# A change to a kernel

A Trainium2 kernel in raw Bass. Each change is traced through the code before it is run; then its result is given, and at the end why.

## The inputs

From the reference program:

~~~python
kernel_name = 'mk_gnn_ffn_d2_gnn_r16_1f936d'
~~~

The reference program's inputs, by name, type and shape:

~~~text
x: float32 [625, 512]
src: int32 [20000]
dst: int32 [20000]
L0_gnn_W_conv: float32 [512, 128]
L0_gnn_b_conv: float32 [128]
L0_gnn_W_lin: float32 [128, 512]
L0_gnn_b_lin: float32 [512]
L0_ffn_Wa: float32 [3, 160, 160]
L0_ffn_ba: float32 [3, 160]
L0_ffn_Ws: float32 [3, 160, 160]
L0_ffn_bs: float32 [3, 160]
L1_gnn_W: float32 [3, 512, 512]
L1_gnn_b: float32 [3, 512]
L1_ffn_Wr: float32 [15, 512]
L1_ffn_br: float32 [15]
L1_ffn_W1: float32 [16, 512, 2048]
L1_ffn_b1: float32 [16, 2048]
L1_ffn_W2: float32 [16, 2048, 512]
L1_ffn_b2: float32 [16, 512]
~~~

## The kernel

This version passes the check below. Parts that the changes do not touch are left out, as marked.

~~~python
from contextlib import ExitStack
import numpy as np
import concourse.bass as bass
from concourse import mybir
F32 = mybir.dt.float32
BF16 = mybir.dt.bfloat16
F16 = mybir.dt.float16
I32 = mybir.dt.int32
U32 = mybir.dt.uint32
ALU = mybir.AluOpType
ACT = mybir.ActivationFunctionType
AX = mybir.AxisListType
N_NODES, DIM, N_EDGES = 625, 512, 20000
NCH = 5
NC = N_NODES // NCH
KD = DIM // 128
HALF = (N_NODES + 1) // 2
NPAD = 2 * HALF
HALVES = ((0, HALF), (HALF, N_NODES))
EPS = 1e-5
RING = 4
GROUP = RING * NC
EG = N_EDGES // GROUP
LAST = NC + 2
SW = NPAD + 2
DW = NC + 1
ACT_D = 3
GE = 160
GM, GT = 128, GE - 128
CASES = 4
NT = CASES + 1
NF = 5
RESULT = 100
FCOLS = 108
CHANGED = 162
NE, HID = 16, 2048
MH = HID // 128
SA, SB_ = 64, 32
ROWS = SA + SB_
FIXED = 4
LARGE = 10
MORE = (N_NODES - 1) // SA
MAX_PAIRS = NE // 2 + -(-MORE // 2)
TAB = 2 * MAX_PAIRS
ROUND = 12582912.0
EMPTY = 8192.0
def build(nc, x, src, dst, Wconv, bconv, Wlin, blin, Wa, ba, Ws, bs, Wg, bg, Wr, br, W1, b1, W2, b2, out):
    ctx = ExitStack()
    with ctx:
        ctx.enter_context(nc.allow_non_contiguous_dma(reason="small bias columns"))
        def sb(name, shape, dt=F32):
            return ctx.enter_context(nc.sbuf_tensor(name, shape, dt))
        def sem(name):
            return ctx.enter_context(nc.semaphore(name))
        w1_sb = [sb(f"w1_{b}", [128, KD, HID]) for b in range(2)]
        w2_sb = [sb(f"w2_{b}", [128, MH, DIM]) for b in range(2)]
        xs = sb("xs", [128, NCH, DIM])
        xn = sb("xn", [128, NCH, DIM])
        XT = sb("XT", [128, 4 * NPAD])
        H = sb("H", [128, NCH * DIM])
        FB = sb("FB", [128, 4 * NPAD])
        C = sb("C", [128, NCH, NPAD])
        G = sb("G", [128, KD * DIM])
# ... lines 64 to 89 left out
        P = ctx.enter_context(nc.psum_tensor("P", [128, 8, 512], F32))
        x_dram = nc.dram_tensor("normed_rows", [N_NODES, DIM], F32, kind="Internal").ap()
# ... lines 92 to 96 left out
        S = H[:, 0:RING * SW // 2].bitcast(BF16).rearrange("p (r n) -> p r n", r=RING)
        D = H[:, RING * SW // 2:RING * (SW + DW) // 2].bitcast(BF16).rearrange("p (r n) -> p r n", r=RING)
# ... lines 99 to 118 left out
        y3T = H[:, 2 * N_NODES:3 * N_NODES]
        stats2 = H[:, 2000:2000 + NCH * 12].rearrange("p (c s v) -> p c s v", c=NCH, s=2)
        feat = FB[0:NC, 0:NCH * GT].rearrange("p (c f) -> p c f", c=NCH)
        w3_T = G[:, 1792:1792 + NT * GT].rearrange("p (t n) -> p t n", t=NT)
        agg0 = H[:, 0:N_NODES]
        def ffn_features(layer, t):
            if t < CASES:
                return (FB if layer else XT)[:, t * N_NODES:(t + 1) * N_NODES]
            return H[:, layer * N_NODES:(layer + 1) * N_NODES]
        def ffn_group(g):
            layer, h, t = g // (2 * NT), g // NT % 2, g % NT
            return (layer, t) + HALVES[h]
        bg2_b = FB[:, 0:DIM]
        fold = FB[:, DIM:DIM + 16]
        lgT = FB[:, 640:640 + N_NODES]
        wr_nat = XT[0:15, 1280:1280 + DIM]
        h_sb = H[:, 0:3 * DIM].rearrange("p (t n) -> p t n", t=3)
        xT = [H[:, 1536 + b * KD * SA:1536 + (b + 1) * KD * SA].rearrange("p (k s) -> p k s", k=KD) for b in range(2)]
        xTB = H[:, 2048:2048 + KD * SB_].rearrange("p (k s) -> p k s", k=KD)
        hT = FB[:, 0:MH * SA].rearrange("p (m s) -> p m s", m=MH)
        hTB = FB[:, MH * SA:MH * ROWS].rearrange("p (m s) -> p m s", m=MH)
        y_sb = [xs[:, NCH - 1, b * 256:(b + 1) * 256] for b in range(2)]
        y_sbB = H[:, 2176:2304]
        sel = XT[:, 2048:2048 + NCH * SA].rearrange("p (c s) -> p c s", c=NCH)
        x_row = xn[:, NCH - 1, 0:256]
        x_rowB = xn[0:2 * SB_, NCH - 1, 256:512]
        w2_two = XT[:, 0:HID].rearrange("p (m n) -> p m n", m=4)
        maps = C[:, :, :].rearrange("p c n -> p (c n)")[:, HID:NCH * NPAD]
        in_tile, tok_tile = (maps[:, i * 140:i * 140 + (TAB + 2) * NCH].rearrange("p (t c) -> p t c", c=NCH) for i in range(2))
        slots = maps[:, 280:280 + NCH * SA].rearrange("p (c s) -> p c s", c=NCH)
        slotsB = maps[:, 600:600 + NCH * SB_].rearrange("p (c s) -> p c s", c=NCH)
        rows_f = maps[:, 760:760 + 3 * (TAB + 2)].rearrange("p (a t) -> p a t", a=3)
        rows_i = maps[:, 850:850 + 3 * (TAB + 2)].bitcast(I32).rearrange("p (a t) -> p a t", a=3)
        row_in, row_inB, row_outB, *row_out = (maps[:, 940 + i:941 + i].bitcast(I32) for i in range(5))
        row_inB = row_inB[0:2 * SB_, :]
        row_one = maps[:, 945:946].bitcast(I32)
        row_one_f = maps[:, 946:947]
        half_ofB = maps[:, 950:951]
        spos = maps[:, 955:955 + NCH]
        b1_nat = H[0:2 * NE, 0:HID // 2]
        b1T = FB[:, 1536:1536 + NE * (MH + 1)].rearrange("p (e m) -> p e m", e=NE)
        b1T_flat = FB[:, 1536:1536 + NE * (MH + 1)]
        bT = [FB[:, 1824 + b * (MH + 1):1824 + (b + 1) * (MH + 1)] for b in range(2)]
        w1_two = [G[:, 0:HID]] + [a[:, :, :].rearrange("p c n -> p (c n)")[:, 0:HID] for a in (C, xs, xn)]
        b2_rows = FB[:, 1900:1900 + DIM]
        part, half_of, quarter_of, part_t = (small[:, 756 + i:757 + i] for i in range(4))
        token = small[:, 721:721 + NCH]
        def sv(at, *dims):
            n = int(np.prod(dims))
            v = small[:, at:at + n]
            names = " ".join(f"d{i}" for i in range(len(dims)))
            if len(dims) > 1:
                v = v.rearrange(f"p ({names}) -> p {names}", **{f"d{i}": d for i, d in enumerate(dims)})
            return v
        leaf = sv(150, NCH, NE)
        keys = sv(716, NCH)
        oh16 = small[:, 230:230 + NCH * NE // 2].bitcast(BF16).rearrange("p (c e) -> p c e", e=NE)
        s_edges, s_x, s_wconv, s_blin, s_cols = (sem(n) for n in ("edges_in", "x_in", "wconv_in", "blin_in", "cols_in"))
        s_wlin, s_ffnw, s_win, s_gw, s_bg2 = (sem(n) for n in ("wlin_in", "ffnw_in", "win_in", "gnnw_in", "bg2_in"))
        s_w1 = [[sem(f"w1_in{b}_{j}") for j in range(2)] for b in range(2)]
        s_w2_two = sem("w2_in_tile2_quarter")
        s_w1_two, s_w2_end, s_w1q = sem("w1_in_tiles2_5"), sem("w2_in_end"), sem("tile0_w1_block_used")
        s_w2 = [[sem(f"w2_in{b}_{h}") for h in range(2)] for b in range(2)]
        s_iota, s_ident, s_rev, s_ones, s_loops, s_winz = (sem(n) for n in
            ("iota_ready", "ident_ready", "rev_ready", "ones_ready", "loops_ready", "win_cleared"))
        s_pool = sem("pool_chain")
        s_wz = sem("ffn_weights_cleared")
        s_dve = sem("dve_chain")
        s_var, s_std, s_ln = sem("var_ready"), sem("std_ready"), sem("layernorm_ready")
        s_tp, s_tpc = sem("transposed"), sem("transposed_copied")
        s_h0, s_h0c = sem("h0_ready"), sem("h0_copied")
        s_onehot, s_used, s_dhot = ([sem(f"{name}{t}") for t in range(NCH)] for name in ("onehot_ready", "onehot_used", "target_steps_ready"))
        s_er, s_mm, s_ecol, s_mmrow, s_range = (sem(n) for n in ("edge_floats", "group_min_max", "edge_columns", "min_max_rows", "ranges_ready"))
        s_stepi, s_unstep = sem("step_places"), sem("unstep_ready")
        s_blk, s_ahead = sem("block_counted"), sem("feature_columns_ready")
        s_cast = sem("edge_columns_copied")
        s_sq, s_deg, s_ct, s_turned, s_A = (sem(n) for n in
            ("sqrt_degree_ready", "degree_ready", "block_copied", "block_turned", "adjacency_ready"))
        s_agg0, s_agg0c, s_lin, s_x1 = sem("agg0_ready"), sem("agg0_copied"), sem("lin_ready"), sem("x1_ready")
        s_feat, s_fT, s_fTc, s_wmid, s_wmidc = (sem(n) for n in ("feat_ready", "featT", "featT_copied", "wmid_T", "wmid_copied"))
        s_fm, s_fd, s_fa, s_y3 = sem("ffn_mm"), sem("ffn_dve_copied"), sem("ffn_act_copied"), sem("ffn_out_ready")
        s_fz = sem("features_cleared")
        s_sel, s_selx, s_row1, s_idx1 = (sem(n) for n in ("tile0_selector_ready", "tile1_selector_ready", "tile1_tokens", "tile1_rows_known"))
        s_y3c, s_wint = sem("ffn_out_copied"), sem("win_tail_copied")
        s_xsum = sem("x1_plus_norm")
        s_gh, s_ghc, s_ga, s_gac, s_x3 = (sem(n) for n in ("gnn_h", "gnn_h_copied", "gnn_agg", "gnn_agg_copied", "x3_ready"))
        s_lg, s_oh, s_rank, s_table = (sem(n) for n in ("logits", "onehot16", "ranks", "table_ready"))
        s_wrz, s_fold, s_lgT, s_lgc = (sem(n) for n in ("router_cleared", "fold_ready", "logits_by_feature", "logits_copied"))
        s_b2, s_b1, s_b1T, s_b1Tc = (sem(n) for n in
            ("b2_in", "b1_in", "b1_transposed", "b1_copied"))
        s_b2z, s_xst, s_ost, s_slots, s_rows, s_idx = (sem(n) for n in
            ("b2_cleared", "normed_stored", "x3_stored", "slots_ready", "slot_rows", "row_numbers"))
        s_xr, s_xrB, s_rowB = sem("tile_rows_in"), sem("more_rows_in"), sem("more_cleared")
        s_yst, s_ystB = [sem(f"tile_out_stored{b}") for b in range(2)], sem("more_out_stored")
        s_ycpB, s_rin, s_held, s_yfree = sem("more_out_copied"), sem("row_numbers_picked"), sem("gpsimd_held"), sem("tile_out_free")
        s_xrow, s_xrowc = sem("tile0_rows"), sem("tile0_rows_copied")
        s_xT, s_xTc = sem("tile_transposed"), sem("tile_copied")
        s_h, s_hc, s_hT, s_gelu, s_l2 = (sem(n) for n in ("hidden_bank", "hidden_copied", "hidden_transposed", "gelu_done", "expert_out"))
        s_bTc, s_ycp, s_w1u = sem("tile_bias_copied"), sem("y_copied"), sem("w1_rows_used")
        s_xTB, s_xTBc, s_hB, s_hBc, s_hTB, s_geluB = (sem(n) for n in ("more_transposed",
            "more_copied", "more_hidden", "more_hidden_copied", "more_hidden_transposed", "more_gelu"))
        block = ctx.enter_context(nc.Block())
        ALL_CHUNKS = ((0, NCH),)
        LAST_CHUNKS = ((0, 3), (3, 4), (4, 5))
        def rows16(n):
            return ((0, n // 16 * 16), (n // 16 * 16, n))
        n_ffnw = [0]
        @block.sync
        def _(sp):
            for i, e in enumerate((src, dst)):
                sp.dma_start(ei[:, i, :], e.rearrange("(g e) -> g e", e=GROUP)).then_inc(s_edges, 16)
            xv = x.rearrange("(c p) d -> p c d", p=NC)
            for a, b in rows16(NC):
                sp.dma_start(xs[a:b, :, :], xv[a:b]).then_inc(s_x, 16)
            sp.dma_start(wconv, Wconv.rearrange("(k p) n -> p k n", p=128)).then_inc(s_wconv, 16)
            sp.wait_ge(s_wz, 1)
            sp.dma_start(bconv_c[:, :], bconv.rearrange("(p a) -> p a", a=1)).then_inc(s_cols, 16)
            for l in range(2):
                sp.dma_start(bg_c[:, l, :], bg[l, :].rearrange("(k p) -> p k", p=128)).then_inc(s_cols, 16)
            sp.dma_start(br_b[0:NC, :], br.rearrange("(a n) -> a n", a=1).to_broadcast([NC, 15])).then_inc(s_cols, 16)
            for q, (w, b) in enumerate(((Wa, ba), (Ws, bs))):
                loads = [(wnat[:, q, :], w[1, 0:GM, 0:GM]),
                         (wnat[:, 2, 2 * q * GT:2 * (q + 1) * GT].rearrange("p (s n) -> p s n", s=2),
# ... lines 242 to 265 left out
            for b in range(2):
# ... lines 267 to 269 left out
                for h in range(2):
                    sp.dma_start(w2_sb[b][:, 8 * h:8 * h + 8, :],
                                 W2[b, h * HID // 2:(h + 1) * HID // 2, :].rearrange("(p m) n -> p m n", p=128)).then_inc(s_w2[b][h], 16)
            sp.wait_ge(s_blk, NCH)
# ... lines 274 to 284 left out
            def w1_block(e, k):
                j, r = k // 2, k % 2
                return W1[e, j * 256:(j + 1) * 256, :].rearrange("(p r) n -> p r n", r=2)[:, r, :]
            def first_of_two(k):
                sp.dma_start(w1_two[k], w1_block(2, k)).then_inc(s_w1_two, 16)
            first_of_two(0)
            sp.wait_ge(s_b2z, 1)
# ... lines 292 to 295 left out
                    sp.dma_start(out[c * NC + a:c * NC + b, :], xs[a:b, c, :]).then_inc(s_ost, 16)
                sp.wait_ge(s_ln, 3 * NCH + c + 1)
                for a, b in rows16(NC):
                    sp.dma_start(x_dram[c * NC + a:c * NC + b, :], xn[a:b, c, :]).then_inc(s_xst, 16)
            sp.wait_ge(s_ga, 4 * KD + NCH)
            sp.dma_start(b1_nat, b1.rearrange("e (h n) -> (e h) n", h=2)).then_inc(s_b1, 16)
            first_of_two(1)
            sp.wait_ge(s_ost, 16 * 2 * NCH)
            first_of_two(2)
            sp.wait_ge(s_lgT, 2)
            sp.dma_start(w2_two, W2[2, 0:HID // 2, :].rearrange("(p m) n -> p m n", p=128)[:, 0:4, :]).then_inc(s_w2_two, 16)
            sp.wait_ge(s_xst, 16 * 2 * NCH)
            sp.wait_ge(s_xrow, 1)
            first_of_two(3)
            for k in range(KD):
                if k < KD - 1:
                    sp.wait_ge(s_w1q, k + 1)
                else:
                    sp.wait_ge(s_h, 2)
                sp.dma_start(w1_sb[0][:, k, :], w1_block(3, k)).then_inc(s_w1[0][k // 2], 16)
            sp.wait_ge(s_table, 1)
            load_end = sp.value_load(npairs_t[0:1, 1:2], min_val=NE // 2 - 2, max_val=MAX_PAIRS - 2)
            def expert(i):
                return sp.value_load(tab[0:1, bass.ds(i, 1)], min_val=0, max_val=NE - 1)
            e = expert(4)
            for k in range(KD):
                j, r = k // 2, k % 2
                if k < KD - 1:
                    sp.wait_ge(s_w1q, KD - 1 + k + 1)
                else:
                    sp.wait_ge(s_h, 4)
                sp.dma_start(w1_sb[1][:, k, :], W1[bass.ds(e, 1), j * 256:(j + 1) * 256, :].rearrange("a (p r) n -> p (a r) n", r=2)[:, r, :]).then_inc(s_w1[1][j], 16)
            for q in range(1, 4):
                h, r = q // 2, q % 2
                sp.wait_ge(s_l2, q + 1)
                sp.dma_start(w2_sb[0][:, 4 * q:4 * q + 4, :],
                             W2[2, h * HID // 2:(h + 1) * HID // 2, :].rearrange("(p m) n -> p m n", p=128)[:, 4 * r:4 * r + 4, :]).then_inc(s_w2[0][h], 16)
            def half_used(j, user):
                if j == 0:
                    sp.wait_ge(s_w1u, user)
                else:
                    sp.wait_ge(s_h, 2 * user + 2)
            def load_w1(i, b, user):
                e = expert(i)
                for j in range(2):
                    half_used(j, user)
                    sp.dma_start(w1_sb[b][:, 2 * j:2 * j + 2, :],
                                 W1[bass.ds(e, 1), j * 256:(j + 1) * 256, :].rearrange("a (p r) n -> p (a r) n", r=2)).then_inc(s_w1[b][j], 16)
            def load_w1_five():
                e = expert(5)
                for k in range(KD):
                    j, r = k // 2, k % 2
                    half_used(j, 2)
                    sp.dma_start(w1_two[k], W1[bass.ds(e, 1), j * 256:(j + 1) * 256, :].rearrange("a (p r) n -> p (a r) n", r=2)[:, r, :]).then_inc(s_w1_two, 16)
            def load_w2(i, b, end=False):
                e = expert(i)
                for h in range(2):
                    w = W2[bass.ds(e, 1), h * HID // 2:(h + 1) * HID // 2, :].rearrange("a (p m) n -> p (a m) n", p=128)
                    sp.wait_ge(s_l2, 4 * (i - 2) + 2 * h + 2)
                    if end and h == 1:
                        sp.dma_start(w2_sb[b][:, 8:12, :], w[:, 0:4, :]).then_inc(s_w2[b][1], 16)
                        sp.dma_start(w2_sb[b][:, 12:16, :], w[:, 4:8, :]).then_inc(s_w2_end, 16)
                    else:
                        sp.dma_start(w2_sb[b][:, 8 * h:8 * h + 8, :], w).then_inc(s_w2[b][h], 16)
            load_w2(3, 1)
            load_w1_five()
            load_w2(4, 0)
            load_w1(6, 0, user=3)
            load_w2(5, 1)
            load_w1(7, 1, user=4)
            load_w2(6, 0)
            load_w2(7, 1)
            with sp.Fori(3, load_end) as p:
                for b in range(2):
                    load_w1(2 * p + b + 2, b, user=2 * p + b)
                    load_w2(2 * p + b + 2, b)
            for b in range(2):
                load_w1(2 * load_end + b + 2, b, user=2 * load_end + b)
                load_w2(2 * load_end + b + 2, b, end=(b == 1))
        @block.gpsimd
        def _(pool):
            n = [0]
            def link(ins):
                n[0] += 1
                ins.then_inc(s_pool, 1)
                pool.wait_ge(s_pool, n[0])
            nc.gpsimd.iota(iota_i[:, :], pattern=[[1, NPAD]], base=0, channel_multiplier=0).then_inc(s_iota, 1)
            nc.gpsimd.iota(part_i, pattern=[[0, 1]], base=0, channel_multiplier=1)
            nc.gpsimd.iota(rev_i, pattern=[[0, NCH * 4], [-1, 16]], base=16, channel_multiplier=0).then_inc(s_rev, 1)
            nc.gpsimd.memset(wnat[:, 4, :], 0.0)
            nc.gpsimd.memset(b3_c[:, :], 0.0)
            nc.gpsimd.memset(w3_T, 0.0).then_inc(s_wz, 1)
            nc.gpsimd.memset(wr_T[:, :, :], 0.0).then_inc(s_wrz, 1)
            link(nc.gpsimd.memset(ident[:, :], 0.0))
            nc.gpsimd.affine_select(out=ident[:, :], in_=ident[:, :], compare_op=ALU.not_equal, fill=1.0, base=0,
                                    pattern=[[-1, 128]], channel_multiplier=1).then_inc(s_ident, 1)
            nc.gpsimd.iota(step_i, pattern=[[2 * NC, NCH], [2, DW]], base=-1, channel_multiplier=0).then_inc(s_stepi, 1)
            nc.gpsimd.memset(ones[:, :], 1.0).then_inc(s_ones, 1)
            link(nc.gpsimd.memset(ones16[:, :], 1.0))
            nc.gpsimd.affine_select(out=tri16[:, :], in_=ones16[:, :], compare_op=ALU.is_gt, fill=0.0, base=0,
                                    pattern=[[1, 128]], channel_multiplier=-1).then_inc(s_ones, 1)
            nc.gpsimd.memset(S[:, :, NPAD:SW], 1.0).then_inc(s_ones, 1)
            link(nc.gpsimd.memset(loops[:, :], 0.0))
            nc.gpsimd.affine_select(out=ident16, in_=ident16, compare_op=ALU.not_equal, fill=1.0, base=0,
                                    pattern=[[-1, NC]], channel_multiplier=1)
            link(nc.gpsimd.memset(step16, 2.0))
            nc.gpsimd.affine_select(out=step16, in_=step16, compare_op=ALU.is_ge, fill=0.0, base=0,
                                    pattern=[[-1, DW]], channel_multiplier=1).then_inc(s_loops, 1)
            link(nc.gpsimd.memset(unstep, 0.0))
            link(nc.gpsimd.affine_select(out=unstep, in_=unstep, compare_op=ALU.not_equal, fill=0.5, base=0,
                                         pattern=[[-1, NC]], channel_multiplier=1))
            nc.gpsimd.affine_select(out=unstep, in_=unstep, compare_op=ALU.not_equal, fill=-0.5, base=-1,
                                    pattern=[[-1, NC]], channel_multiplier=1).then_inc(s_unstep, 1)
            nc.gpsimd.memset(G[:, 1024:1024 + 4 * GE], 0.0).then_inc(s_winz, 1)
            pool.wait_ge(s_turned, NCH)
            nc.gpsimd.memset(feat, 0.0).then_inc(s_fz, 1)
            pool.wait_ge(s_ahead, 1)
            pool.wait_ge(s_feat, 1)
            for c in range(NCH):
                nc.gpsimd.tensor_scalar(xn[0:NC, c, FCOLS:DIM], xs[0:NC, c, FCOLS:DIM], mv[0:NC, c, 0:1], rstd[0:NC, c:c + 1],
                                        ALU.subtract, ALU.mult).then_inc(s_ln, 1)
            pool.wait_ge(s_ln, 2 * NCH)
            nc.gpsimd.tensor_tensor(xs[0:NC, :, :], xs[0:NC, :, :], xn[0:NC, :, :], ALU.add).then_inc(s_xsum, 1)
            pool.wait_ge(s_gh, NCH * 3)
            nc.gpsimd.memset(b2_rows, 0.0).then_inc(s_b2z, 1)
            def hold(sem, value):
                pool.wait_ge(sem, value)
                pool.sem_inc(s_held, 1)
            def pick(to, which, i, count):
                nc.gpsimd.tensor_copy(to, rows_i[0:to.shape[0], which, bass.ds(i, 1)]).then_inc(s_rin, 1)
                hold(s_rin, count)
            def gather(i, count):
                pick(row_in, 0, i, count)
                nc.gpsimd.indirect_dma_start(out=x_row, out_offset=None, in_=x_dram.rearrange("t (g n) -> (t g) n", g=2),
                                             in_offset=bass.IndirectOffsetOnAxis(ap=row_in, axis=0),
                                             bounds_check=2 * N_NODES - 1, oob_is_err=False).then_inc(s_xr, 16)
            def scatter(p, b, count):
                i = 2 * p + b
                if not (isinstance(p, int) and p == 0):
                    hold(s_yst[b], 16 * p)
                pool.sem_inc(s_yfree, 1)
                pick(row_out[b], 0, i, count)
                hold(s_ycp, i + 2)
                nc.gpsimd.indirect_dma_start(out=out.rearrange("t (g n) -> (t g) n", g=2),
                                             out_offset=bass.IndirectOffsetOnAxis(ap=row_out[b], axis=0), in_=y_sb[b], in_offset=None,
                                             bounds_check=2 * N_NODES - 1, oob_is_err=False, compute_op=ALU.add).then_inc(s_yst[b], 16)
# ... lines 442 to 457 left out
            def move_rows(p, b):
                i = 2 * p + b
                hold(s_xT, i + 2)
                gather(i + 2, 2 * i + 3)
                scatter(p, b, 2 * i + 4)
                if isinstance(p, int) and i == LARGE:
                    pool.wait_ge(s_ycpB, 1)
                    nc.gpsimd.indirect_dma_start(out=out.rearrange("t (g n) -> (t g) n", g=4),
                                                 out_offset=bass.IndirectOffsetOnAxis(ap=row_outB, axis=0), in_=y_sbB, in_offset=None,
                                                 bounds_check=4 * N_NODES - 1, oob_is_err=False, compute_op=ALU.add).then_inc(s_ystB, 16)
# ... lines 468 to 483 left out
        def _(act):
            batch_no = [0]
            def sqrt_var(batches=ALL_CHUNKS):
                for first, end in batches:
                    batch_no[0] += 1
                    act.wait_ge(s_var, batch_no[0])
                    nc.scalar.activation(rstd[0:NC, first:end], rstd[0:NC, first:end], ACT.Sqrt).then_inc(s_std, 1)
            tp_no = [0]
            def copy_chunk(c, bank):
                tp_no[0] += 1
                act.wait_ge(s_tp, tp_no[0])
                nc.scalar.activation(XTn[:, :, c * NC:(c + 1) * NC], P[:, bank, 0:KD * NC].rearrange("p (k n) -> p k n", k=KD),
                                     ACT.Copy).then_inc(s_tpc, 1)
            def copy_transposed(bank=0):
                for c in range(NCH):
                    copy_chunk(c, bank + c)
            act.wait_ge(s_ones, 3)
            nc.scalar.activation(rstd[0:1, 0:1], ones[0:1, 0:1], ACT.Sqrt)
            act.wait_ge(s_rev, 1)
            nc.scalar.activation(part, part_i, ACT.Copy)
            nc.scalar.activation(rev[:, :, :].rearrange("p c n -> p (c n)"), rev_i[:, 0:NCH * 64], ACT.Copy)
            act.wait_ge(s_stepi, 1)
            nc.scalar.activation(step_at.rearrange("p t n -> p (t n)"), step_i, ACT.Copy, scale=0.5).then_inc(s_cast, 1)
            act.wait_ge(s_ecol, 1)
            nc.scalar.activation(ef[0:NC, :, :, 0:EG], P[0:NC, 6, 0:2 * RING * EG].rearrange("p (s j g) -> p s j g", s=2, j=RING),
                                 ACT.Copy).then_inc(s_cast, 1)
            act.wait_ge(s_cast, 2)
            act.wait_ge(s_range, 1)
            def groups(t):
                length = act.value_load(ranges[0:1, 1, t:t + 1], min_val=1, max_val=EG)
                return (act.value_load(ranges[0:1, 0, t:t + 1], min_val=0, max_val=EG - 1) if t else 0), length
            def target_onehots(t, of):
                lo_g, length = of
                with act.Fori(0, length) as u:
                    for j in range(ACT_D):
                        act.wait_ge(s_used[t], u * RING + j + 1)
                        nc.scalar.activation(D[0:NC, j, :], step_at[0:NC, t, :], ACT.Sign, bias=ef[0:NC, 1, j, bass.ds(lo_g + u, 1)],
                                             scale=-1.0).then_inc(s_dhot[t], 1)
            def root_degree(t):
                act.wait_ge(s_deg, t + 1)
                if t >= 2:
                    act.wait_ge(s_A, t - 1)
                nc.scalar.activation(disr[t % 2], P[0:NC, 2 * (t % 3) + 1, 128:128 + DW], ACT.Sqrt, bias=ones[0:NC, 0:1]).then_inc(s_sq, 1)
            of = groups(0)
            target_onehots(0, of)
            of = groups(1)
            def copy_block(t):
                b0 = 2 * (t % 3)
                act.wait_ge(s_blk, t + 1)
                if t >= 2:
                    act.wait_ge(s_turned, t - 1)
                nc.scalar.activation(ct[t % 2][:, 0:GROUP], P[0:DW, b0, 0:GROUP], ACT.Copy)
                nc.scalar.activation(ct[t % 2][:, GROUP:GROUP + LAST], P[0:DW, b0 + 1, 0:LAST], ACT.Copy).then_inc(s_ct, 1)
            copy_block(0)
            act.wait_ge(s_wmid, 1)
            nc.scalar.activation(wmid[:, 0:4, :], P[:, 6, :].rearrange("p (b n) -> p b n", b=4), ACT.Copy).then_inc(s_wmidc, 1)
            nc.scalar.activation(wmid[:, 4, :], P[:, 7, 128:256], ACT.Copy).then_inc(s_wmidc, 1)
            act.wait_ge(s_wrz, 1)
            nc.scalar.activation(wr_T[:, :, 0:15], P[:, 7, 0:KD * 15].rearrange("p (k o) -> p k o", k=KD), ACT.Copy).then_inc(s_wmidc, 1)
            sqrt_var()
            copy_chunk(0, 4)
            copy_chunk(1, 5)
            target_onehots(1, of)
            copy_chunk(2, 6)
            for t in range(1, NCH):
                if t < NCH - 1:
                    target_onehots(t + 1, groups(t + 1))
                root_degree(t - 1)
                copy_block(t)
                if t == 4:
                    copy_chunk(3, 6)
            root_degree(NCH - 1)
            def scaled_h0(c):
                act.wait_ge(s_A, c + 1)
                act.wait_ge(s_h0, max(1, c - 1))
                nc.scalar.activation(h0[0:NC, c, :], P[0:NC, 7, c * 128:(c + 1) * 128] if c < 3 else P[0:NC, c + 1, 0:128],
                                     ACT.Copy, scale=dis_c[0:NC, c:c + 1]).then_inc(s_h0c, 1)
            for c in range(3):
                scaled_h0(c)
            copy_chunk(4, 6)
            for c in range(3, NCH):
                scaled_h0(c)
            act.wait_ge(s_cols, 16 * 4)
            for i, (a, b) in enumerate(HALVES):
                act.wait_ge(s_agg0, i + 1)
                nc.scalar.activation(agg0[:, a:b], P[:, 2 + i, 0:b - a], ACT.Identity, bias=bconv_c[:, 0:1]).then_inc(s_agg0c, 1)
            sqrt_var()
            act.wait_ge(s_ffnw, n_ffnw[0])
            for g in range(1, 4 * NT, 2):
                layer, t, a, b = ffn_group(g)
                act.wait_ge(s_fm, g + 1)
                nc.scalar.activation(ffn_features(layer, t)[:, a:b], P[:, g % 8, 0:b - a], ACT.Relu,
                                     bias=(bf_c[:, t:t + 1] if layer else 0.0)).then_inc(s_fa, 1)
            for h, (a, b) in enumerate(HALVES):
                act.wait_ge(s_y3, h + 1)
                nc.scalar.activation(y3T[:, a:b], P[:, 4 + h, 0:b - a], ACT.Identity, bias=b3_c[:, 0:1]).then_inc(s_y3c, 1)
            sqrt_var()
            copy_transposed()
            for l in range(2):
                for g in range(2 * KD):
                    m, (a, b) = g // 2, HALVES[g % 2]
                    act.wait_ge(s_ga, l * (2 * KD) + g + 1)
                    nc.scalar.activation(XTn[:, m, a:b], P[:, (5 + g) % 8, 0:b - a], ACT.Relu,
                                         bias=bg_c[:, l, m:m + 1]).then_inc(s_gac, 1)
            sqrt_var(LAST_CHUNKS[0:2])
            for c in range(4):
                copy_chunk(c, 2 + c)
            sqrt_var(LAST_CHUNKS[2:3])
            act.wait_ge(s_lgT, 1)
            nc.scalar.activation(lgT[:, 0:4 * NC], P[:, 7, 0:4 * NC], ACT.Copy).then_inc(s_lgc, 1)
            copy_chunk(4, 6)
            nc.scalar.activation(rstd[0:1, 0:1], ones[0:1, 0:1], ACT.Gelu)
            act.sem_inc(s_ycp, 1)
            act.wait_ge(s_ost, 16 * 2 * NCH)
            act.wait_ge(s_b1T, 1)
            nc.scalar.activation(b1T[:, :, 0:MH].rearrange("p e (q r) -> p e q r", r=8),
                                 P[:, 5, 0:256].rearrange("p (r e q) -> p e q r", r=8, q=2), ACT.Copy)
            nc.scalar.activation(b1T[:, :, MH], ident[:, 0:NE], ACT.Copy).then_inc(s_b1Tc, 1)
            act.wait_ge(s_b1Tc, 1)
            nc.scalar.activation(bT[0], b1T[:, 0, :], ACT.Copy).then_inc(s_bTc, 1)
            for t in range(2):
                act.wait_ge(s_h, t + 1)
                nc.scalar.activation(h_sb[:, t, :].rearrange("p (r n) -> p r n", r=4), P[:, t, :].rearrange("p (n r) -> p r n", r=4), ACT.Copy).then_inc(s_hc, 1)
            def tile_out(p, b):
                i = 2 * p + b
                more = isinstance(p, int) and i == LARGE
                act.wait_ge(s_bTc, i + 1)
                for rd in range(2):
                    act.wait_ge(s_hT, 2 * i + rd + 1)
                    for j in range(8):
                        m, c = 8 * rd + j, 2 * (j % 4) + j // 4
                        g = nc.scalar.activation(hT[:, m, :], P[:, 3 + rd, c * SA:(c + 1) * SA], ACT.Gelu, bias=bT[b][:, m:m + 1])
# ... lines 616 to 642 left out
        def _(pe):
            def keep_warm(n, data, bank=7, width=DIM):
                for _ in range(n):
                    nc.tensor.matmul(P[:, bank, 0:width], ident[0:NC, :], data, start=True, stop=True)
# ... lines 647 to 664 left out
            def count_block(t):
# ... lines 666 to 681 left out
                for i in range(2):
                    mm = nc.tensor.matmul(P[0:DW, b0 + i, 0:2], step16[0:NC, :], loops[0:NC, 0:2], start=False, stop=True, skip_group_check=True)
                    if i == 0 and t < NCH - 1:
                        mm.then_inc(s_used[t + 1], RING)
                mm.then_inc(s_blk, 1)
            def turn_block(t):
                b0 = 2 * (t % 3)
                pe.wait_ge(s_ct, t + 1)
                pe.wait_ge(s_unstep, 1)
                nc.tensor.matmul(P[0:NC, b0 + 1, 0:NC], ct[t % 2][:, 4 * NC:5 * NC], unstep[0:DW, :], start=True, stop=True)
                deg = ct[t % 2][:, GROUP + LAST - 1:GROUP + LAST]
                nc.tensor.matmul(P[0:NC, b0 + 1, 128:128 + NC], deg.to_broadcast([DW, NC]), unstep[0:DW, :], start=True, stop=True)
                nc.tensor.matmul(P[0:NC, b0 + 1, 128 + NC:128 + DW], unstep[0:DW, :], deg, start=True, stop=True).then_inc(s_deg, 1)
                for m in range(4):
                    tr = nc.tensor.matmul(P[0:NC, b0, m * NC:(m + 1) * NC], ct[t % 2][:, m * NC:(m + 1) * NC], unstep[0:DW, :], start=True, stop=True)
                tr.then_inc(s_turned, 1)
            def transpose_chunk(c, bank):
                for k in range(KD):
                    t = nc.tensor.transpose(P[:, bank, k * NC:(k + 1) * NC], xn[0:NC, c, k * 128:(k + 1) * 128], ident[0:NC, 0:NC])
                t.then_inc(s_tp, 1)
            def conv_chunk(c, bank, at):
                pe.wait_ge(s_tpc, c + 1)
                for k in range(KD):
                    mm = nc.tensor.matmul(P[0:NC, bank, at:at + 128], XTn[:, k, c * NC:(c + 1) * NC],
                                          wconv[:, k, :], start=(k == 0), stop=(k == KD - 1))
                if c >= 2:
                    mm.then_inc(s_h0, 1)
# ... lines 709 to 742 left out
            def transpose_norm(bank=0):
                ln_no[0] += 1
                for c in range(NCH):
                    pe.wait_ge(s_ln, (ln_no[0] - 1) * NCH + c + 1)
                    transpose_chunk(c, bank + c)
# ... lines 748 to 772 left out
            def bank_free(g):
                if g >= 8:
                    pe.wait_ge(evicted[g % 2], (g - 8) // 2 + 1)
                return g % 8
            def part(t):
                return slice(t * GT, (t + 1) * GT)
# ... lines 779 to 819 left out
            def gnn_h(l, first=False):
                pe.wait_ge(s_gw, 16 * (l + 1))
                for c in range(NCH):
                    if first:
                        pe.wait_ge(s_tpc, NCH + c + 1)
                    for k in range(KD):
                        if not first and c == 0 and k in (0, KD - 1):
                            pe.wait_ge(s_gac, l * (2 * KD) - (2 if k == 0 else 0))
                        mm = nc.tensor.matmul(P[0:NC, c, :], XTn[:, k, c * NC:(c + 1) * NC], Gw[:, k, :], start=(k == 0), stop=(k == KD - 1))
                    mm.then_inc(s_gh, 1)
# ... lines 830 to 847 left out
            def logits(bank, a, b):
                for k in range(KD):
                    mm = nc.tensor.matmul(P[32 * k:32 * (k + 1), bank, 0:b - a], wr_T[:, k, :], XTn[:, k, a:b], start=True, stop=True)
                mm.then_inc(s_lgT, 1)
            def logit_rows(c):
                return nc.tensor.matmul(P[0:NC, 1, c * 16:(c + 1) * 16], lgT[:, c * NC:(c + 1) * NC], fold, start=True, stop=True)
# ... lines 854 to 883 left out
            def turn_rows(i):
                for j in range(2):
                    t = nc.tensor.transpose(P[:, 6, 256 + j * 128:256 + (j + 1) * 128], x_row.rearrange("p (n r) -> p r n", r=2)[:, j, :], ident[:, :])
                t.then_inc(s_xT, 1)
# ... lines 888 to 906 left out
            def slot_tokens():
                pe.wait_ge(s_slots, 1)
                for which, n, at in ((0, SA, slots), (1, SB_, slotsB), (2, SB_, slotsB)):
                    for c in range(NCH):
                        for g in range(2 if which == 2 else 128 // n):
                            mm = nc.tensor.matmul(P[g * n:(g + 1) * n, 5, 256 + which * 32:256 + which * 32 + TAB + 2], at[0:NC, c, :],
                                                  tok_tile[0:NC, :, c], start=(c == 0), stop=(c == NCH - 1), skip_group_check=True)
                mm.then_inc(s_rows, 1)
            def first_layer(p, b):
                i = 2 * p + b
                more = isinstance(p, int) and i == LARGE
                early = isinstance(p, int) and i < 2
                pe.wait_ge(s_xTc, i + 1)
                static = isinstance(p, int) and p < 3
                own = not (static and i in (2, 5))
                buffer = (0, 1, None, 0, 1, None)[i] if static else b
                blocks = [w1_sb[buffer][:, k, :] for k in range(KD)] if own else w1_two
                w1a = [w.rearrange("p (h n g r) -> p h g n r", h=2, g=2, r=4) for w in blocks]
                def first_ready(j):
                    if not own:
                        pe.wait_ge(s_w1_two, 16 * KD * (1 if i == 2 else 2))
                    elif static:
                        pe.wait_ge(s_w1[buffer][j], {0: 16, 1: 16, 3: 48, 4: 48}[i])
                    else:
                        pe.wait_ge(s_w1[b][j], 16 * p + 16)
                def first_a(h, k):
                    for g in range(2):
                        mm = nc.tensor.matmul(P[g * SA:(g + 1) * SA, h, :], xT[b][:, k, :], w1a[k][:, h, g],
                                              start=(k == 0), stop=(k == KD - 1))
                    if k == KD - 1:
                        mm.then_inc(s_h, 1)
                    elif h == 1 and early:
                        mm.then_inc(s_w1q, 1)
                    elif early and i == 1 and h == 0 and k == 2:
                        mm.then_inc(s_w1u, 1)
                    elif h == 1 and k == 1 and not more:
                        mm.then_inc(s_w1u, 1)
                def first_b(k):
                    for g in range(4):
                        mm = nc.tensor.matmul(P[g * SB_:(g + 1) * SB_, 2, :], xTB[:, k, :], w1a[k][:, g // 2, g % 2],
                                              start=(k == 0), stop=(k == KD - 1))
                    if k == KD - 1:
                        mm.then_inc(s_hB, 1)
                    elif k == 1:
                        mm.then_inc(s_w1u, 1)
                if more:
                    pe.wait_ge(s_xTBc, 1)
                for j in range(2):
                    first_ready(j)
                    ks = (2 * j, 2 * j + 1)
                    if early:
                        for k in ks:
                            for h in range(2):
                                first_a(h, k)
                        continue
                    for k in ks:
                        first_a(0, k)
                    if more and j == 1:
                        for k in ks:
                            first_b(k)
                    for k in ks:
                        first_a(1, k)
                    if more and j == 0:
                        for k in ks:
                            first_b(k)
            def tile(p, b, end=False):
                i = 2 * p + b
                more = isinstance(p, int) and i == LARGE
                first = isinstance(p, int) and i == 0
                second = isinstance(p, int) and i == 1
                def turn(to, h):
                    for j in range(4):
                        t = nc.tensor.transpose(P[:, to, j * 128:(j + 1) * 128], h_sb[:, h, j * 128:(j + 1) * 128], ident[:, :])
                    return t
                if not second:
                    first_layer(p, b)
                if first:
                    pe.wait_ge(s_xr, 16)
                    turn_rows(1)
                pe.wait_ge(s_hc, 2 * i + 1)
                turn(3, 0).then_inc(s_hT, 1)
                pe.wait_ge(s_bTc, i + 1)
                pe.wait_ge(s_ycp, i + 1)
                for g in range(2):
                    nc.tensor.matmul(P[g * SA:(g + 1) * SA, 7, 0:256], bT[b][:, MH:MH + 1].to_broadcast([128, SA]),
                                     b2_rows[:, g * 256:(g + 1) * 256], start=True, stop=False)
                if not (first or second or end):
                    pe.wait_ge(s_xr, 16 * i + 16)
                    turn_rows(i + 1)
                pe.wait_ge(s_hc, 2 * i + 2)
                turn(4, 1).then_inc(s_hT, 1)
                if first:
                    first_layer(0, 1)
                    slot_tokens()
                def second_a(q):
                    apart = isinstance(p, int) and i == 2
                    if apart and q == 0:
                        pe.wait_ge(s_w2_two, 16)
                    elif q % 2 == 0 or (apart and q == 1):
                        if b or first or q < 2:
                            pe.wait_ge(s_w2[b][q // 2], 16 * (p + 1))
                        else:
                            pe.wait_ge(s_w2[0][1], 16 * (p + 2))
                    elif end and q == 3:
                        pe.wait_ge(s_w2_end, 16)
                    pe.wait_ge(s_gelu, 4 * i + q + 1)
                    for m in range(4 * q, 4 * q + 4):
                        for g in range(2):
                            w2 = w2_two[:, m] if apart and q == 0 else w2_sb[b][:, m]
                            mm = nc.tensor.matmul(P[g * SA:(g + 1) * SA, 7, 0:256], hT[:, m, :], w2[:, g * 256:(g + 1) * 256],
                                                  start=False, stop=(m == MH - 1))
                    if not more:
                        mm.then_inc(s_l2, 1)
                def second_b(q):
                    pe.wait_ge(s_geluB, q + 1)
                    if q == 0:
                        for g in range(4):
                            nc.tensor.matmul(P[g * SB_:(g + 1) * SB_, 5, 0:128], bT[b][:, MH:MH + 1].to_broadcast([128, SB_]),
                                             b2_rows[:, g * 128:(g + 1) * 128], start=True, stop=False)
                    for m in range(4 * q, 4 * q + 4):
                        for g in range(4):
                            mm = nc.tensor.matmul(P[g * SB_:(g + 1) * SB_, 5, 0:128], hTB[:, m, :], w2_sb[b][:, m, g * 128:(g + 1) * 128],
                                                  start=False, stop=(m == MH - 1))
                    mm.then_inc(s_l2, 1)
                second_a(0)
                if more:
                    pe.wait_ge(s_hBc, 1)
                    turn(0, 2).then_inc(s_hTB, 1)
                    second_a(1)
                    second_a(2)
                    second_b(0)
                    second_b(1)
                    second_a(3)
                    second_b(2)
                    second_b(3)
                    return
                for q in range(1, 4):
                    if second and q == 3:
                        pe.wait_ge(s_xr, 32)
                        turn_rows(2)
                    second_a(q)
            for p in range(3):
                for b in range(2):
                    tile(p, b)
            pe.wait_ge(s_table, 1)
            last = pe.value_load(npairs_t[0:1, 0:1], min_val=NE // 2 - 1, max_val=MAX_PAIRS - 1)
            with pe.Fori(3, LARGE // 2) as p:
                for b in range(2):
                    tile(p, b)
            pe.wait_ge(s_xrB, 16)
            for r in range(2):
                t = nc.tensor.transpose(P[:, 2, r * 2 * SB_:(r + 1) * 2 * SB_], x_rowB.rearrange("p (n r) -> p r n", r=2)[:, r, :],
                                        ident[0:2 * SB_, 0:2 * SB_])
            t.then_inc(s_xTB, 1)
            for b in range(2):
                tile(LARGE // 2, b)
            with pe.Fori(LARGE // 2 + 1, last) as p:
                for b in range(2):
                    tile(p, b)
            for b in range(2):
                tile(last, b, end=(b == 1))
        @block.vector
        def _(dve):
            n = [0]
            def link(ins):
                n[0] += 1
                ins.then_inc(s_dve, 1)
                dve.wait_ge(s_dve, n[0])
            tt, ts, stt = nc.vector.tensor_tensor, nc.vector.tensor_scalar, nc.vector.scalar_tensor_tensor
# ... lines 1076 to 1105 left out
            def groups(t):
                length = dve.value_load(ranges[0:1, 1, t:t + 1], min_val=1, max_val=EG)
                return (dve.value_load(ranges[0:1, 0, t:t + 1], min_val=0, max_val=EG - 1) if t else 0), length
            def onehots(t, of):
                lo_g, length = of
                with dve.Fori(0, length) as u:
                    for j in range(RING):
                        dve.wait_ge(s_used[t], u * RING + j + 1)
                        hot = ts(S[0:NC, j, 0:NPAD], iota[0:NC, :], ef[0:NC, 0, j, bass.ds(lo_g + u, 1)], None, ALU.is_equal)
                        if j >= ACT_D:
                            hot = ts(D[0:NC, j, :], step_at[0:NC, t, :], ef[0:NC, 1, j, bass.ds(lo_g + u, 1)], 2.0, ALU.is_lt, ALU.mult)
                        hot.then_inc(s_onehot[t], 1)
            def into_c(t):
                b0, cols = 2 * (t % 3), slice(t * NC, (t + 1) * NC)
                dve.wait_ge(s_sq, t + 1)
                link(nc.vector.reciprocal(disr[t % 2], disr[t % 2]))
                nc.vector.tensor_copy(dis_c[0:NC, t:t + 1], disr[t % 2][:, NC:DW])
                dve.wait_ge(s_turned, t + 1)
                tt(C[0:NC, 0:4, cols], P[0:NC, b0, 0:4 * NC].rearrange("p (m n) -> p m n", m=4),
                   disr[t % 2][:, 0:NC].unsqueeze(1).to_broadcast([NC, 4, NC]), ALU.mult)
                tt(C[0:NC, 4, cols], P[0:NC, b0 + 1, 0:NC], disr[t % 2][:, 0:NC], ALU.mult).then_inc(s_A, 1)
            batch_no = [0]
            def norm(chunk_ready=None, batches=ALL_CHUNKS, ahead=0, halves=False):
                for first, end in batches:
                    for c in range(first, end):
                        if chunk_ready:
                            chunk_ready(c)
                        last = nc.vector.bn_stats(stats2[0:NC, c, 0, :] if halves else stats[0:NC, c, :], xs[0:NC, c, 0:CHANGED if halves else DIM])
                    link(last)
                    for c in range(first, end):
                        last = nc.vector.bn_aggr(mv[0:NC, c, :], stats2[0:NC, c].rearrange("p s v -> p (s v)") if halves else stats[0:NC, c, :])
                    link(last)
                    ts(rstd[0:NC, first:end], mv[0:NC, first:end, 1], EPS, None, ALU.add).then_inc(s_var, 1)
                    batch_no[0] += 1
                    dve.wait_ge(s_std, batch_no[0])
                    link(nc.vector.reciprocal(rstd[0:NC, first:end], rstd[0:NC, first:end]))
                    if ahead:
                        for c in range(first, end):
                            last = ts(xn[0:NC, c, 0:ahead], xs[0:NC, c, 0:ahead], mv[0:NC, c, 0:1], rstd[0:NC, c:c + 1], ALU.subtract, ALU.mult)
                        link(last)
                        dve.sem_inc(s_ahead, 1)
                        continue
                    for c in range(first, end):
                        ts(xn[0:NC, c, :], xs[0:NC, c, :], mv[0:NC, c, 0:1], rstd[0:NC, c:c + 1], ALU.subtract, ALU.mult).then_inc(s_ln, 1)
            of = groups(0)
# ... lines 1151 to 1166 left out
            def x1_chunk(c):
                dve.wait_ge(s_lin, c + 1)
                tt(xs[0:NC, c, :], xs[0:NC, c, :], P[0:NC, c, :], ALU.add).then_inc(s_x1, 1)
                dve.wait_ge(s_x1, c + 1)
# ... lines 1171 to 1233 left out
            def x3_chunk(c):
                dve.wait_ge(s_ga, 4 * KD + c + 1)
                link(tt(xn[0:NC, c, :], P[0:NC, (5 + c) % 8, :], bg2_b[0:NC, :], ALU.add))
                stt(xs[0:NC, c, :], xn[0:NC, c, :], 0.0, xs[0:NC, c, :], ALU.max, ALU.add).then_inc(s_x3, 1)
                dve.wait_ge(s_x3, c + 1)
# ... lines 1239 to 1285 left out
            def copy_inputs(i, b):
                dve.wait_ge(s_xT, i + 1)
                nc.vector.tensor_copy(xT[b].rearrange("p (g j) s -> p j g s", g=2),
                                      P[:, 6, 256:512].rearrange("p (j g s) -> p j g s", j=2, g=2)).then_inc(s_xTc, 1)
# ... lines 1290 to 1334 left out
            def number_rows():
# ... lines 1336 to 1351 left out
                for which, per, of in ((0, 2.0, half_of), (1, 4.0, quarter_of), (2, 2.0, half_ofB)):
# ... lines 1353 to 1356 left out
                    ts(rows_i[0:rows, which, :], rows_f[0:rows, which, :], of[0:rows, :], None, ALU.add).then_inc(s_idx, 1)
            def tile_copies(p, b, end=False):
                i = 2 * p + b
                if isinstance(p, int) and i == 0:
                    number_rows()
                    return
                e = dve.value_load(tab[0:1, bass.ds(i, 1)], min_val=0, max_val=NE - 1)
                for t in range(2):
                    dve.wait_ge(s_h, 2 * i + t + 1)
                    nc.vector.tensor_copy(h_sb[:, t, :].rearrange("p (r n) -> p r n", r=4), P[:, t, :].rearrange("p (n r) -> p r n", r=4)).then_inc(s_hc, 1)
                    if t == 0:
                        nc.vector.tensor_copy(bT[b], b1T_flat[:, bass.ds(e * (MH + 1), MH + 1)]).then_inc(s_bTc, 1)
                if isinstance(p, int) and i == LARGE:
                    dve.wait_ge(s_hB, 1)
                    nc.vector.tensor_copy(h_sb[:, 2, :].rearrange("p (r n) -> p r n", r=4), P[:, 2, :].rearrange("p (n r) -> p r n", r=4)).then_inc(s_hBc, 1)
                if not end:
                    copy_inputs(i + 1, 1 - b)
            for b in range(2):
# ... lines 1375 to 1386 left out
            for b in range(2):
                tile_copies(last, b, end=(b == 1))
_INS = ["x", "src", "dst", "L0_gnn_W_conv", "L0_gnn_b_conv", "L0_gnn_W_lin", "L0_gnn_b_lin", "L0_ffn_Wa", "L0_ffn_ba",
        "L0_ffn_Ws", "L0_ffn_bs", "L1_gnn_W", "L1_gnn_b", "L1_ffn_Wr", "L1_ffn_br", "L1_ffn_W1", "L1_ffn_b1",
        "L1_ffn_W2", "L1_ffn_b2"]
def kernel(**inputs):
# ... lines 1393 to 1398 left out
    for name in _INS:
        a = _np.ascontiguousarray(inputs[name])
        arrays[f"in_{name}"] = a
        args.append(nc.dram_tensor(f"in_{name}", a.shape, _mybir.dt.from_np(a.dtype), kind="ExternalInput").ap())
    args.append(nc.dram_tensor("out_0", (N_NODES, DIM), _mybir.dt.float32, kind="ExternalOutput").ap())
# ... lines 1404 to 1407 left out
~~~

## The check

Each version is built for the chip and then run in the instruction-level simulator with its race detector on. The run must end, and the outputs must be finite and agree with the reference within bounds. A version can fail by a data race, a semaphore race, a deadlock, NaN or inf, wrong values, a read of memory that it has not written, or a refusal by the build. The simulator fills memory that was never written with NaN and refuses most reads of bytes that still belong to an earlier tile.

## Change 1, to the kernel above

~~~diff
--- before.py
+++ after.py
@@ -354,7 +354,8 @@
                     sp.wait_ge(s_l2, 4 * (i - 2) + 2 * h + 2)
                     if end and h == 1:
                         sp.dma_start(w2_sb[b][:, 8:12, :], w[:, 0:4, :]).then_inc(s_w2[b][1], 16)
-                        sp.dma_start(w2_sb[b][:, 12:16, :], w[:, 4:8, :]).then_inc(s_w2_end, 16)
+                        for m in (4, 6):
+                            sp.dma_start(w2_sb[b][:, 8 + m:10 + m, :], w[:, m:m + 2, :]).then_inc(s_w2_end, 16)
                     else:
                         sp.dma_start(w2_sb[b][:, 8 * h:8 * h + 8, :], w).then_inc(s_w2[b][h], 16)
             load_w2(3, 1)
@@ -548,10 +549,12 @@
             for t in range(1, NCH):
                 if t < NCH - 1:
                     target_onehots(t + 1, groups(t + 1))
-                root_degree(t - 1)
-                copy_block(t)
-                if t == 4:
-                    copy_chunk(3, 6)
+                if t < NCH - 1:
+                    root_degree(t - 1)
+                    copy_block(t)
+            copy_block(NCH - 1)
+            root_degree(NCH - 2)
+            copy_chunk(3, 6)
             root_degree(NCH - 1)
             def scaled_h0(c):
                 act.wait_ge(s_A, c + 1)
@@ -1011,6 +1014,8 @@
                         pe.wait_ge(s_w2_end, 16)
                     pe.wait_ge(s_gelu, 4 * i + q + 1)
                     for m in range(4 * q, 4 * q + 4):
+                        if end and m == 14:
+                            pe.wait_ge(s_w2_end, 32)
                         for g in range(2):
                             w2 = w2_two[:, m] if apart and q == 0 else w2_sb[b][:, m]
                             mm = nc.tensor.matmul(P[g * SA:(g + 1) * SA, 7, 0:256], hT[:, m, :], w2[:, g * 256:(g + 1) * 256],
~~~

### Trace

1. Hunks in order.
   - Hunk 1, sync queue, `load_w2` with `end and h == 1`. One DMA of `w[:, 4:8, :]` into `w2_sb[b][:, 12:16, :]` becomes two, for `m` in (4, 6), each adding 16 to `s_w2_end`.
   - Hunk 2, ACT, blocks 3 and 4 of the adjacency. `copy_block(4)` now precedes `root_degree(3)`. Touched: `P` banks 1 to 3 and 6, `ct`, `disr`, `s_sq`, `s_ct`, `s_tpc`.
   - Hunk 3, PE, `second_a`. In the `end` tile a wait for `s_w2_end` at 32 is added before `m == 14`. The earlier `pe.wait_ge(s_w2_end, 16)` stays.

2. Shapes of hunk 1. `w` is `W2[e, 1024:2048, :]` viewed as 128 x 8 x 512.
   - m=4: source `w[:, 4:6, :]`, destination rows 12:14.
   - m=6: source `w[:, 6:8, :]`, destination rows 14:16.
   - Together they cover 12:16 exactly once, as before. Each partition's run is 2 x 512 floats, and the outer dimension is 128 on both sides. Both accesses are in bounds, with no dtype change and no overlap.

3. Are the old bytes of rows 12:16 still in use when the new DMAs start? The guard before the branch is `sp.wait_ge(s_l2, 4 * (i - 2) + 2 * h + 2)`. With h=1 it reaches `4*(i-2)+4`, the count after the fourth `mm.then_inc(s_l2, 1)` of tile i-2. For the LARGE tile, the four `second_b` increments take the place of the `second_a` ones. Both new DMAs stand behind this wait, so the overwrite is ordered.

4. Order in hunk 2.
   - Before, t=4 gave `root_degree(3)`, `copy_block(4)`, `copy_chunk(3, 6)`, then `root_degree(4)`.
   - After, t=1, 2, 3 are unchanged: `target_onehots(t+1)`, `root_degree(t-1)`, `copy_block(t)`. Then come `copy_block(4)`, `root_degree(3)`, `copy_chunk(3, 6)`, `root_degree(4)`.
   - `NCH - 2` is 3, so each block appears once. The k-th `s_sq` and k-th `s_ct` still belong to block k-1, and `tp_no` reaches 4 at `copy_chunk(3, 6)` as before.

5. Can `copy_block(4)` wait on something that now comes after it? It waits for `s_blk` 5 and `s_turned` 3.
   - `s_turned` 3 comes from `turn_block(2)`, which needs `s_ct` 3 and `s_unstep`; ACT has already given `s_ct` 3.
   - `s_blk` 5 comes from `count_block(4)`. It needs DVE and ACT one-hots for block 4, and ACT's were made at t=3.
   - A cycle would need DVE to run `into_c(3)`, with its `dve.wait_ge(s_sq, 4)`, before `onehots(4)`, or PE to wait for `s_A` 4 before counting block 4. The DVE calls are in the left-out lines 1151 to 1166, and the opening of `count_block` is left out. Banks 2 and 3 of block 4 were last used by block 1, whose release would be `s_A` 2, already supplied through `s_sq` 2. No printed line forms a cycle.

6. Buffers in hunk 2.
   - `copy_block(4)` writes `ct[0]`, last used by block 2; `s_turned` 3 closes it.
   - `root_degree(3)` writes `disr[1]`, last read in `into_c(1)`; `act.wait_ge(s_A, 2)` closes it.
   - It reads bank `2*(3%3)+1` = 1 after `s_deg` 4. `copy_block(4)` reads banks 2 and 3.
   - Could `turn_block(4)`, released earlier by `s_ct` 5, overwrite bank 1? Its `b0` is 2, so it writes banks 2 and 3 only. `into_c(3)` still waits for `s_sq` 4. Nothing printed lets the moved read meet a writer.

7. Which call reaches hunk 3? `tile(last, 1, end=True)`. For q=3, `q % 2 == 0` is false and `apart` is false, so the `elif end and q == 3` arm waits for 16. `s_gelu` follows, then m=12, 13, a wait for 32, then m=14, 15. The total is 32, so both waits can be met and PE does not hang.

8. What does the value 16 prove? Sync issues, with nothing between them:
   - DMA X: rows 12:14, `s_w2_end` += 16.
   - DMA Y: rows 14:16, `s_w2_end` += 16.

   The Trainium skill's "DMA: Bandwidth & Descriptors" says a DMA's increment of 16 is made of +1s from separate engines. With two DMAs in flight on one semaphore, a lower threshold can pass before the first has landed, because the second's early completions fill the count. It also says completion is not FIFO per issuing engine. For example, 15 engines finish X and one of those also finishes Y: the count is 16 while X's last engine has not landed. Then `w2_sb[1][:, 12]` on that engine's partitions is still the old expert's weights when PE reads it at m=12.

9. Does another wait cover X before m=12? `s_gelu` is ACT's. At q=2 the tile waits for `s_w2[1][1]`, which belongs to the DMA of rows 8:12. Neither counts X, and SP does not wait between X and Y. The wait for 32 comes after the m=12 and m=13 matmuls and protects only 14:16. The suspicion stands: the wait for 16 can be met by increments of either DMA.

10. Is this pattern present elsewhere in printed code?
    - Tile 2 has two quarter DMAs on `s_w2[0][1]`, and its wait is `16 * (p + 2)` = 48, counting the initial 16 plus both.
    - `s_w1_two` is awaited at `16 * KD`, the sum of four loads, then at 128 once four more were issued after the first use.
    - `s_w1[0][0]` is awaited at 48 for tile 3, again the full sum.

    These waits take whole sums. The old `s_w2_end` had a single DMA and a single wait for 16. The new partial threshold differs from all of them.

11. Weighing. The ACT reorder has unseen neighbours but no printed cycle or overwrite, and the shapes are right. The fault is the wait for `s_w2_end` at 16 with two unordered DMAs adding to it. It stands on every run as a wait that different increments can meet. Stale weights at rows 12:14 are its possible consequence, so the semaphore report is ranked before a data race. The forecast is a semaphore race at the last tile's fourth quarter.

Verdict before the run: it fails with a semaphore race (chance of passing: 9 in 100).

### Result

The version failed with a semaphore race.

~~~text
SemaphoreRace: PE (I-3997) waits for semaphore $116 w2_in_end >= 16, which can be met by SP (I-667) (incremented it to 16) and also by SP (I-672) (incremented it to 32): on hardware the wait may pass after either.
~~~

## Trying a fix

Step 8 found it: I-667 and I-672 are its DMAs X and Y, whose increments to 16 and 32 both satisfy I-3997's wait on w2_in_end ($116). X needs a count that Y cannot feed; a second semaphore for Y keeps the split and the early start.

~~~diff
--- before.py
+++ after.py
@@ -179,4 +179,5 @@
         s_w2_two = sem("w2_in_tile2_quarter")
         s_w1_two, s_w2_end, s_w1q = sem("w1_in_tiles2_5"), sem("w2_in_end"), sem("tile0_w1_block_used")
+        s_w2_tail = sem("w2_in_tail")
         s_w2 = [[sem(f"w2_in{b}_{h}") for h in range(2)] for b in range(2)]
         s_iota, s_ident, s_rev, s_ones, s_loops, s_winz = (sem(n) for n in
@@ -355,6 +356,6 @@
                     if end and h == 1:
                         sp.dma_start(w2_sb[b][:, 8:12, :], w[:, 0:4, :]).then_inc(s_w2[b][1], 16)
-                        for m in (4, 6):
-                            sp.dma_start(w2_sb[b][:, 8 + m:10 + m, :], w[:, m:m + 2, :]).then_inc(s_w2_end, 16)
+                        for m, landed in ((4, s_w2_end), (6, s_w2_tail)):
+                            sp.dma_start(w2_sb[b][:, 8 + m:10 + m, :], w[:, m:m + 2, :]).then_inc(landed, 16)
                     else:
                         sp.dma_start(w2_sb[b][:, 8 * h:8 * h + 8, :], w).then_inc(s_w2[b][h], 16)
@@ -1016,5 +1017,5 @@
                     for m in range(4 * q, 4 * q + 4):
                         if end and m == 14:
-                            pe.wait_ge(s_w2_end, 32)
+                            pe.wait_ge(s_w2_tail, 16)
                         for g in range(2):
                             w2 = w2_two[:, m] if apart and q == 0 else w2_sb[b][:, m]
~~~

Each semaphore now has one DMA and one wait for its full 16, so rows 12:14 and 14:16 are each proved landed before their matmuls. The new risk is one more semaphore: about 140 are declared, with `w2_in_end` the seventeenth at $116, which leaves some room below 256. The ACT reorder could still hide a race, but the run had already reached the last tile's wait. Chance of passing: 92 in 100.

The patched version passed the check.

The pass confirms that separate full counts remove the report; the patched version was not run on a chip. It cures the fault: a pass of the 16 now proves rows 12:14 landed. It adds no wait to the changed version, keeps the split, the early start and the ACT reorder, and costs one semaphore. For the ACT reorder, whose neighbours are partly left out, the pass shows only that it is clean under the check.

## Why change 1 failed

The rule is in the Trainium skill's "DMA: Bandwidth & Descriptors": the 16 is made of +1s from engines that finish independently. When a wait counts a DMA's increment, an increment that it did not count is safe only when ordered after the wait or after the increments it counted; Y's was neither. Before the change one DMA and its full count protected all of rows 12:16.

A chip could be harmed: PE could read rows 12 and 13 still holding the previous expert's weights. Not run; the page reports such stale reads on trn2.

The trace in hindsight. The forecast was right. Step 8 decided it, with step 9 excluding any other cover for rows 12:14. The result settles which report comes first: the semaphore race, not a data race. Step 5 rested partly on left-out lines, the DVE calls and the opening of `count_block`; the patched version keeps the ACT reorder unchanged and passes, so under the check that order neither deadlocks nor races.

To carry over. When one DMA is split into several on a shared semaphore so that a consumer can start earlier, check every threshold below the full sum: unless each later DMA is issued only after the earlier one has landed or after the consumer's wait for it has passed, a part that is awaited before the rest needs its own semaphore, or the consumer must wait for the full sum.
